# A change to a kernel

A Trainium2 kernel in raw Bass. Each change is traced through the code before it is run; then its result is given, and at the end why.

## The inputs

From the reference program:

~~~python
kernel_name = 'mk_sandwich_d1_jaxref_r8_5b6e8d'
~~~

The reference program's inputs, by name, type and shape:

~~~text
L0_attn_x: float32 [1, 2048, 128]
L0_attn_W_DQ: float32 [128, 32]
L0_attn_W_UQ: float32 [32, 128]
L0_attn_W_QR: float32 [32, 64]
L0_attn_W_DKV: float32 [128, 32]
L0_attn_W_UK: float32 [32, 128]
L0_attn_W_UV: float32 [32, 128]
L0_attn_W_KR: float32 [128, 4]
L0_attn_W_O: float32 [128, 128]
L0_ffn_w1_w: float32 [512, 128]
L0_ffn_w1_s: float32 [512]
L0_ffn_w2_w: float32 [512, 128]
L0_ffn_w2_s: float32 [512]
L0_ffn_h1_w: float32 [512, 512]
L0_ffn_h1_s: float32 [512]
L0_ffn_h2_w: float32 [512, 512]
L0_ffn_h2_s: float32 [512]
L0_ffn_w3_w: float32 [128, 512]
L0_ffn_w3_s: float32 [128]
~~~

## The kernel

This version passes the check below.

~~~python
from contextlib import ExitStack
import numpy as np
import concourse.bass as bass
from concourse import mybir
F32 = mybir.dt.float32
F32R = mybir.dt.float32r
BF16 = mybir.dt.bfloat16
ALU = mybir.AluOpType
ACT = mybir.ActivationFunctionType
S = 2048
D = 128
H, DH, DR = 16, 8, 4
DQK = DH + DR
LAT = 32
HID = 512
MB = HID // 128
TILE = 512
NT = S // TILE
NB = TILE // 128
KB = S // 128
NQ = H // 4
PARTS = 3
ROWS = PARTS * PARTS * DQK
VW = DH + 1
EPS = 1e-5
SCALE = 1.0 / float(np.sqrt(np.float32(DQK)))
HI = float(np.exp(80.0 * SCALE))
LO = float(np.exp(-80.0 * SCALE))
PBUF = 4
SLOTS = 3
def steps():
    out = []
    for t in range(NT):
        blocks = []
        for d in range(NB):
            blocks += [NB * t + d] + [t * d + n for n in range(t)] if DIAG_FIRST else [t * d + n for n in range(t)] + [NB * t + d]
        out += [(t, i, kb, max(0, kb - NB * t) * 128) for i, kb in enumerate(blocks)]
    return out
DIAG_FIRST = True
STEPS = steps()
NSTEP = len(STEPS)
KEYS_USED = [1 + max(s for s, (t, _, kb, _) in enumerate(STEPS) if t == NT - 1 and kb // NB == c) for c in range(NT)]
LAST = [NB * (t + 1) * (t + 2) // 2 for t in range(NT)]
EDGE = 7
EVACUATE, TURN, NORMALISE = 1, 3, 3
LAG = 2
SLOT = [h % SLOTS for h in range(2 * NSTEP)]
SLOT_USED = [max(u for u in range(h - 2 * NSTEP, h) if SLOT[u % (2 * NSTEP)] == SLOT[h]) + 1 for h in range(2 * NSTEP)]
LO_STEPS = (28, 30, 32)
LO_PIECES = len(LO_STEPS) * (NQ - 1)
LO_COLS = -(-(3 + 2 * MB) * HID // (LO_PIECES * 128)) * 128
LNB = 4
LN2_ORDER = [("att", 0), ("ffn", 0), ("att", 1), ("att", 2), ("ffn", 1), ("att", 3), ("ffn", 2), ("ffn", 3)]
LN2_NTH = {what: NT + n for n, what in enumerate(LN2_ORDER)}
LN2_SLOT = {what: (NT + n) % LNB for n, what in enumerate(LN2_ORDER)}
FFN_PLAN = [("h1", 1, 0), ("h1", 2, 0), ("h1", 3, 0), ("gate", 0, 1), ("up", 0, 1), ("gate", 1, 1), ("up", 1, 1), ("h2", 0, 0),
            ("gate", 2, 1), ("up", 2, 1), ("h2", 1, 0), ("gate", 3, 1), ("up", 3, 1), ("h2", 2, 0), ("h2", 3, 0),
            ("h1", 0, 1), ("down", 0, 0)]
FF_BANKS = 6
def ffn_counts():
    signals = {"mm": ("gate", "up", "h1", "h2", "down"), "act": ("gate", "h1", "h2", "down"), "dve": ("gate", "up"),
               "low": ("h1", "h2"), "u": ("up",)}
    at, total = {}, {}
    for kind, tiles in (("first", (1,)), ("mid", (0, 1)), ("last", (0,))):
        for name, stages in signals.items():
            n = 0
            for pos, (stage, m, tile) in enumerate(FFN_PLAN):
                if tile in tiles:
                    n += stage in stages
                    at[kind, name, pos] = n
            total[kind, name] = n
    return at, total
AT, TOTAL = ffn_counts()
def build(nc, x, wdown, wup, table, ident, mask, wo, w12, h12, w3, scales, out):
    with ExitStack() as ctx:
        def sb(name, shape, dt=F32, stack=ctx):
            return stack.enter_context(nc.sbuf_tensor(name, shape, dt))
        def sem(name):
            return ctx.enter_context(nc.semaphore(name))
        x_sb = sb("x_sb", [128, KB, D])
        attn = sb("attn", [128, KB, D])
        id_sb = sb("id_sb", [128, 128])
        wo_sb = sb("wo_sb", [128, D])
        sc_sb = sb("sc_sb", [128, 4 * MB + 1])
        w12h = sb("w12h", [128, 2, HID], F32R)
        h12h = sb("h12h", [128, 2, MB, HID], F32R)
        w3h = sb("w3h", [128, MB, D], F32R)
        w_lo = sb("w_lo", [128, LO_PIECES * LO_COLS], F32R)
        w12l = w_lo[:, 0:2 * HID].rearrange("p (g m) -> p g m", g=2)
        w3l = w_lo[:, 2 * HID:3 * HID].rearrange("p (k m) -> p k m", k=MB)
        h12l = w_lo[:, 3 * HID:11 * HID].rearrange("p (g k m) -> p g k m", g=2, k=MB)
        stat = sb("stat", [128, LNB, NB, 6])
        mv = sb("mv", [128, LNB, NB, 2])
        var_eps = sb("var_eps", [128, LNB, NB])
        rstd = sb("rstd", [128, LNB, NB])
        neg_half = sb("neg_half", [128, NB])
        lo_max = sb("lo_max", [128, LO_PIECES])
        lo_any = sb("lo_any", [128, 1])
        ones_col = sb("ones_col", [128, 1])
        lo_flag = sb("lo_flag", [1, 1])
        half_sc = sb("half_sc", [128, 2, MB])
        split = ExitStack()
        parts = [[sb(f"part{n}{b}", [128, PARTS, TILE], BF16, stack=split) for b in range(2)] for n in range(3)]
        resid = [[sb(f"resid{n}{b}", [128, TILE], stack=split) for b in range(2)] for n in range(3)]
        rope = [sb(f"rope{i}", [128, TILE], stack=split) for i in range(3)]
        split.close()
        x1 = sb("x1", [128, KB, D])
        yb = sb("yb", [128, 2, NB, D])
        attnT = sb("attnT", [128, TILE])
        xn2 = sb("xn2", [128, 2, NB, D])
        xTh = sb("xTh", [128, S], F32R)
        xTl = sb("xTl", [128, S], F32R)
        y_sb = sb("y_sb", [128, TILE])
        acc_sb = sb("acc_sb", [128, TILE])
        rcp = sb("rcp", [128, NB, 4])
        o_y = sb("o_y", [128, NB, D])
        att = ExitStack()
        w_raw = sb("w_raw", [128, 2 * MB * HID], stack=att)
        v_all = sb("v_all", [128, KB, NQ, 4 * VW], stack=att)
        v_quad = sb("v_quad", [128, KB, 4, VW], stack=att)
        k_st = sb("k_st", [ROWS, NT, 4 * TILE], BF16, stack=att)
        q_st = sb("q_st", [ROWS, NT, 4 * TILE], BF16, stack=att)
        msk = sb("msk", [128, 128], stack=att)
        zeros = sb("zeros", [128, NB * 4 * VW], stack=att)
        up_sb = sb("up_sb", [128, 512], F32R, stack=att)
        lo_rows = sb("lo_rows", [128, 1], stack=att)
        proj = ExitStack()
        wd_sb = sb("wd_sb", [128, 3 * 128], stack=proj)
        up_raw = sb("up_raw", [128, 512], stack=proj)
        xn = sb("xn", [128, KB, D], stack=proj)
        xnT = sb("xnT", [128, 2, TILE], stack=proj)
        tab = sb("tab", [128, NT, 2, TILE], stack=proj)
        up_hi = sb("up_hi", [128, 512], F32R, stack=proj)
        c_sb = [sb(f"c{i}_sb", [128, TILE], F32R, stack=proj) for i in range(2)]
        proj.close()
        p_sb = sb("p_sb", [128, PBUF, 4, TILE], stack=att)
        att.close()
        ffn = ExitStack()
        g_h = [sb(f"g{i}h", [128, MB, TILE], F32R, stack=ffn) for i in range(3)]
        g_l = [sb(f"g{i}l", [128, MB, TILE], F32R, stack=ffn) for i in range(3)]
        g_f = [sb(f"gf{i}", [128, TILE], stack=ffn) for i in range(4)]
        t_f = [sb(f"tf{i}", [128, TILE], stack=ffn) for i in range(2)]
        r_f = [sb(f"rf{i}", [128, TILE], stack=ffn) for i in range(2)]
        u_f = [sb(f"uf{i}", [128, TILE], stack=ffn) for i in range(2)]
        ffn.close()
        ps = ctx.enter_context(nc.psum_tensor("ps", [128, 8, TILE], F32))
        B_TR, B_C, B_RA, B_RB, B_QC, B_KC, B_V = 0, 1, 3, 4, 5, 6, 7
        B_ACC = 6
        B_MID = [7, 6, 6, 7]
        B_FLAG, B_XT, B_YT = 6, 6, 7
        qk_dram = [nc.dram_tensor(f"qk_parts{t}", [2, NQ, PARTS, DQK, 4, TILE], BF16).ap() for t in range(NT)]
        x_in = [sem(f"x_in{t}") for t in range(NT)]
        tab_in = [sem(f"tab_in{t}") for t in range(NT)]
        id_in = sem("id_in")
        wd_in = sem("wd_in")
        up_in = sem("up_in")
        late_in = sem("late_in")
        ffnw_in = [sem(f"ffnw_in{i}") for i in range(2)]
        up_split = sem("up_split")
        lo_rows_set = sem("lo_rows_set")
        ffnw_split = sem("ffnw_split")
        filled = sem("filled")
        stats_done = sem("stats_done")
        stats_seen = sem("stats_seen")
        mv_done = sem("mv_done")
        var_ready = sem("var_ready")
        rstd_ready = sem("rstd_ready")
        scales_ready = sem("scales_ready")
        xn_ready = sem("xn_ready")
        tr_done = sem("tr_done")
        xnT_ready = sem("xnT_ready")
        down_done = sem("down_done")
        c_hi = sem("c_hi")
        c_lo = sem("c_lo")
        up_done = sem("up_done")
        v_copied = sem("v_copied")
        rope_mul = sem("rope_mul")
        rope_done = sem("rope_done")
        part0 = [sem(f"part0_{n}") for n in range(3)]
        resid0 = [sem(f"resid0_{n}") for n in range(3)]
        part1 = [sem(f"part1_{n}") for n in range(3)]
        part2 = [sem(f"part2_{n}") for n in range(3)]
        parts_out = [sem(f"parts_out{t}") for t in range(NT)]
        k_in = [sem(f"k_in{t}") for t in range(NT)]
        q_in = [sem(f"q_in{t}") for t in range(NT)]
        v_in = sem("v_in")
        scores_done = sem("scores_done")
        exp_done = sem("exp_done")
        clip_done = sem("clip_done")
        pv_done = sem("pv_done")
        acc_zero = sem("acc_zero")
        acc_out = sem("acc_out")
        accT_done = sem("accT_done")
        rcp_done = sem("rcp_done")
        attn_done = sem("attn_done")
        lo_step = sem("lo_step")
        flag_mm = sem("flag_mm")
        flag_ready = sem("flag_ready")
        at_done = sem("at_done")
        attnT_ready = sem("attnT_ready")
        wo_done = sem("wo_done")
        y_copied = sem("y_copied")
        ln_sub = sem("ln_sub")
        ln_mul = sem("ln_mul")
        x1_ready = sem("x1_ready")
        xn2_sub = sem("xn2_sub")
        xn2_ready = sem("xn2_ready")
        t2_done = sem("t2_done")
        xTh_ready = sem("xTh_ready")
        xTl_ready = sem("xTl_ready")
        ff_mm = sem("ff_mm")
        ff_act = sem("ff_act")
        ff_dve = sem("ff_dve")
        g_low = sem("g_low")
        u_low = sem("u_low")
        uh_ready = sem("uh_ready")
        yT_done = sem("yT_done")
        o_ready = sem("o_ready")
        oy_copied = sem("oy_copied")
        o_out = sem("o_out")
        block = ctx.enter_context(nc.Block())
        DOWNS, UPS = 4, 5
        OUTS = 3 * PARTS
        FILLS = 6
        def run(extra, key):
            for what, *args in extra.get(key, []):
                what(*args)
        def run_between(extra, t, stage, m):
            if isinstance(t, int):
                run(extra, (t, stage, m))
        def ffn_tiles(eng, segment):
            segment(-1, "first", None)
            segment(0, "mid", "first")
            with eng.Fori(1, NT - 1) as t:
                segment(t, "mid", "mid")
            segment(NT - 1, "last", "mid")
        def products(kind):
            return [(pos, stage, m) for pos, (stage, m, _) in enumerate(FFN_PLAN) if (kind, "mm", pos) in AT]
        def base(name, t):
            return 0 if isinstance(t, int) and t < 0 else t * TOTAL["mid", name] + TOTAL["first", name]
        def done(name, t, kind, prev, pos, before=False):
            if not before:
                return base(name, t) + AT[kind, name, pos] if (kind, name, pos) in AT else None
            if prev is None or (prev, name, pos) not in AT:
                return None
            return base(name, t) - (TOTAL[prev, name] - AT[prev, name, pos])
        def gelu_buffer(pos):
            return [p for p, (stage, _, _) in enumerate(FFN_PLAN) if stage in ("h1", "h2")].index(pos) % len(g_f)
        def earlier(stages, pos, step, n_all):
            order = [p for p, (stage, _, _) in enumerate(FFN_PLAN) if stage in stages]
            i = order.index(pos) - step
            return order[i % n_all], i < 0
        def wait(eng, semaphore, value):
            if not isinstance(value, int) or value > 0:
                eng.wait_ge(semaphore, value)
        def quads(eng, step, tail):
            for s in range(EDGE):
                step(0, s)
            with eng.Fori(0, NQ - 1) as q:
                for s in range(EDGE, NSTEP):
                    step(q, s)
                for s in range(EDGE):
                    step(q + 1, s)
            for s in range(EDGE, NSTEP):
                step(NQ - 1, s)
            tail()
        @block.sync
        def _(sp):
            x_t = x.rearrange("o (t n p) d -> t p (o n) d", t=NT, p=128)
            def load_x(t):
                sp.dma_start(x_sb[:, NB * t:NB * (t + 1), :], x_t[t]).then_inc(x_in[t], 16)
            def load_table(t):
                sp.dma_start(tab[:, t, :, :], table[:, :, t * TILE:(t + 1) * TILE].rearrange("g p n -> p g n")).then_inc(tab_in[t], 16)
            load_x(0)
            sp.dma_start(id_sb[:], ident).then_inc(id_in, 16)
            sp.dma_start(wd_sb[:], wdown).then_inc(wd_in, 16)
            sp.dma_start(up_raw[:], wup).then_inc(up_in, 16)
            load_x(1)
            load_table(0)
            load_x(2)
            load_x(3)
            for t in range(1, NT):
                load_table(t)
            sp.dma_start(msk[:], mask).then_inc(late_in, 16)
            sp.dma_start(wo_sb[:], wo).then_inc(late_in, 16)
            sp.dma_start(sc_sb[:], scales).then_inc(late_in, 16)
            def load_q(quad, t):
                src = qk_dram[t][0, bass.ds(quad, 1)].rearrange("o i d h n -> (o i d) (h n)")
                sp.dma_start(q_st[:, t, :], src.unsqueeze(1).to_broadcast([PARTS * DQK, PARTS, 4 * TILE])).then_inc(q_in[t], 16)
            def load_k(quad, t):
                for i in range(PARTS):
                    src = qk_dram[t][1, bass.ds(quad, 1)].rearrange("o j d h n -> (o d) j (h n)")
                    sp.dma_start(k_st[i * PARTS * DQK:(i + 1) * PARTS * DQK, t, :], src).then_inc(k_in[t], 16)
            def load_first(t):
                sp.wait_ge(parts_out[t], 16 * OUTS)
                load_k(0, t)
                load_q(0, t)
            def store_part(t, n, i):
                sp.wait_ge((part0, part1, part2)[i][n], t + 1)
                if n < 2:
                    dst = qk_dram[t][n, :, i, 0:DH]
                else:
                    dst = qk_dram[t][:, :, i, DH:DQK].rearrange("x q d h n -> (x q) d h n")
                sp.dma_start(dst.rearrange("q d h n -> q (d h) n"), parts[n][t % 2][:, i, :]).then_inc(parts_out[t], 16)
            for t in range(NT):
                for n, i in ((0, 0), (1, 0), (0, 1), (1, 1), (2, 0), (0, 2), (1, 2), (2, 1), (2, 2)):
                    store_part(t, n, i)
                if t > 0:
                    load_first(t - 1)
            load_first(NT - 1)
            sp.dma_start(w_raw[:, 0:2 * HID].rearrange("p (g m) -> p g m", g=2), w12.rearrange("g p m -> p g m")).then_inc(ffnw_in[0], 16)
            sp.dma_start(w_raw[:, 2 * HID:2 * HID + MB * D].rearrange("p (k m) -> p k m", k=MB),
                         w3.rearrange("(k p) m -> p k m", p=128)).then_inc(ffnw_in[0], 16)
            sp.wait_ge(ffnw_split, 4)
            sp.dma_start(w_raw[:, :].rearrange("p (g k m) -> p g k m", g=2, k=MB),
                         h12.rearrange("g (k p) m -> p g k m", p=128)).then_inc(ffnw_in[1], 16)
            with sp.Fori(0, NQ - 1) as q:
                for t in range(NT - 1):
                    sp.wait_ge(scores_done, q * (2 * NSTEP) + 2 * LAST[t])
                    load_q(q + 1, t)
                for c in range(NT):
                    sp.wait_ge(scores_done, q * (2 * NSTEP) + 2 * KEYS_USED[c])
                    load_k(q + 1, c)
                load_q(q + 1, NT - 1)
            out_t = out.rearrange("o (n p) d -> p (o n) d", p=128)
            def store(t):
                sp.dma_start(out_t[:, bass.ds(t * NB, NB), :], x1[:, bass.ds(t * NB, NB), :]).then_inc(o_out, 16)
            with sp.Fori(0, NT - 1) as t:
                sp.wait_ge(o_ready, t + 2)
                store(t)
            sp.wait_ge(o_ready, NT + 1)
            store(NT - 1)
            sp.wait_ge(o_out, 16 * NT)
        @block.gpsimd
        def _(pool):
            pool.memset(neg_half[:], -0.5).then_inc(filled, 1)
            pool.memset(v_all[:], 1.0).then_inc(filled, 1)
            pool.memset(zeros[:], 0.0).then_inc(filled, 1)
            pool.memset(ones_col[:], 1.0).then_inc(filled, 1)
            pool.memset(w_lo[:, 11 * HID:].bitcast(F32), 0.0).then_inc(filled, 1)
            pool.wait_ge(filled, 5)
            def inverse_root(nth, slot):
                pool.wait_ge(var_ready, nth + 1)
                pool.tensor_tensor(rstd[:, slot, :], var_eps[:, slot, :], neg_half[:], ALU.pow).then_inc(rstd_ready, 1)
            def last_part(n, t):
                pool.wait_ge(part1[n], t + 1)
                pool.tensor_tensor(parts[n][t % 2][:, 2, :], resid[n][t % 2][:], parts[n][t % 2][:, 1, :],
                                   ALU.subtract).then_inc(part2[n], 1)
            inverse_root(0, 0)
            inverse_root(1, 1)
            pool.wait_ge(up_split, 1)
            pool.tensor_tensor(up_sb[:], up_raw[:], up_hi[:].bitcast(F32), ALU.subtract).then_inc(up_split, 1)
            inverse_root(2, 2)
            inverse_root(3, 3)
            for t in range(NT):
                pool.wait_ge(rope_mul, t + 1)
                wait(pool, resid0[2], t)
                pool.tensor_tensor(rope[2][:], rope[0][:], rope[1][:], ALU.add).then_inc(rope_done, 1)
                for n in range(3):
                    last_part(n, t)
            def v_stage(quad, c):
                return pool.tensor_tensor(v_quad[:, NB * c:NB * (c + 1), :, :].rearrange("p k h v -> p k (h v)"),
                                          v_all[:, NB * c:NB * (c + 1), bass.ds(quad, 1), :].rearrange("p k o v -> p k (o v)"),
                                          zeros[:].rearrange("p (k v) -> p k v", k=NB), ALU.add)
            pool.wait_ge(v_copied, NT)
            for c in range(NT):
                v_stage(0, c).then_inc(v_in, 1)
            raw12 = w_raw[:, 0:2 * HID].rearrange("p (g m) -> p g m", g=2)
            raw3 = w_raw[:, 2 * HID:2 * HID + MB * D].rearrange("p (k m) -> p k m", k=MB)
            rawh = w_raw[:, :].rearrange("p (g k m) -> p g k m", g=2, k=MB)
            pool.wait_ge(ffnw_in[0], 32)
            def hi(dst, src):
                flat = zeros[:, 0:1]
                for _ in range(len(src.shape) - 2):
                    flat = flat.unsqueeze(1)
                pool.tensor_tensor(dst, src, flat.to_broadcast(src.shape), ALU.add).then_inc(ffnw_split, 1)
            hi(w12h[:], raw12)
            hi(w3h[:], raw3)
            pool.wait_ge(ffnw_split, 2)
            pool.tensor_tensor(w12l, raw12, w12h[:].bitcast(F32), ALU.subtract).then_inc(ffnw_split, 1)
            pool.tensor_tensor(w3l, raw3, w3h[:].bitcast(F32), ALU.subtract).then_inc(ffnw_split, 1)
            pool.wait_ge(ffnw_in[1], 16)
            hi(h12h[:], rawh)
            pool.wait_ge(ffnw_split, 5)
            pool.tensor_tensor(h12l, rawh, h12h[:].bitcast(F32), ALU.subtract).then_inc(ffnw_split, 1)
            with pool.Fori(0, NQ - 1) as q:
                for c in range(NT):
                    pool.wait_ge(pv_done, q * NSTEP + KEYS_USED[c])
                    v_stage(q + 1, c).then_inc(v_in, 1)
            def normalised_add(dst, res, src, y, slot, nth, ready):
                pool.tensor_tensor(y, src, mv[:, slot, :, 0:1].to_broadcast([128, NB, D]), ALU.subtract).then_inc(ln_sub, 1)
                pool.wait_ge(ln_sub, nth + 1)
                pool.tensor_tensor(y, y, rstd[:, slot, :].unsqueeze(2).to_broadcast([128, NB, D]), ALU.mult).then_inc(ln_mul, 1)
                pool.wait_ge(ln_mul, nth + 1)
                pool.tensor_tensor(dst, res, y, ALU.add).then_inc(ready, 1)
            def root(what):
                inverse_root(LN2_NTH[what], LN2_SLOT[what])
            def make_x1(t):
                y, blocks = yb[:, t % 2, :, :], slice(NB * t, NB * (t + 1))
                pool.wait_ge(rstd_ready, LN2_NTH["att", t] + 1)
                normalised_add(x1[:, blocks, :], x_sb[:, blocks, :], y, y, LN2_SLOT["att", t], t, x1_ready)
            def make_xn2(t):
                what = ("ffn", t)
                root(what)
                slot, y, src = LN2_SLOT[what], xn2[:, t % 2, :, :], x1[:, NB * t:NB * (t + 1), :]
                pool.wait_ge(rstd_ready, LN2_NTH[what] + 1)
                wait(pool, t2_done, t - 1)
                pool.tensor_tensor(y, src, mv[:, slot, :, 0:1].to_broadcast([128, NB, D]), ALU.subtract).then_inc(xn2_sub, 1)
                pool.wait_ge(xn2_sub, t + 1)
                pool.tensor_tensor(y, y, rstd[:, slot, :].unsqueeze(2).to_broadcast([128, NB, D]), ALU.mult).then_inc(xn2_ready, 1)
            root(("att", 0))
            make_x1(0)
            make_xn2(0)
            root(("att", 1))
            make_x1(1)
            root(("att", 2))
            make_x1(2)
            pool.sem_inc(o_ready, 1)
            between = {(-1, 3): [(make_xn2, 1), (root, ("att", 3)), (make_x1, 3), (root, ("ffn", 2)), (root, ("ffn", 3))]}
            def gpsimd_segment(t, kind, prev):
                if prev == "mid":
                    inverse_root(t + (3 * NT - 1), 0)
                    pool.wait_ge(rstd_ready, t + 3 * NT)
                    pool.wait_ge(oy_copied, t)
                    o = x1[:, bass.ds((t - 1) * NB, NB), :]
                    normalised_add(o, o, o_y[:], o_y[:], 0, t + (NT - 1), o_ready)
                for pos, stage, m in products(kind):
                    if stage == "up":
                        pool.wait_ge(uh_ready, done("u", t, kind, prev, pos))
                        pool.tensor_tensor(g_l[0][:, m, :], u_f[m % 2][:], g_h[0][:, m, :].bitcast(F32), ALU.subtract).then_inc(u_low, 1)
                        if isinstance(t, int):
                            run(between, (t, m))
            ffn_tiles(pool, gpsimd_segment)
            inverse_root(4 * NT - 1, 0)
        @block.scalar
        def _(act):
            def rope_part(n, t):
                if n == 0:
                    act.wait_ge(rope_done, t + 1)
                    act.activation(parts[2][t % 2][:, 0, :], rope[2][:], ACT.Copy).then_inc(part0[2], 1)
                else:
                    second_part(2, t)
            def second_part(n, t):
                act.wait_ge(resid0[n], t + 1)
                act.activation(parts[n][t % 2][:, 1, :], resid[n][t % 2][:], ACT.Copy).then_inc(part1[n], 1)
            def copy_xnT(t):
                act.wait_ge(tr_done, t + 1)
                wait(act, down_done, DOWNS * (t - 1))
                act.activation(xnT[:, t % 2, :], ps[:, B_TR, :], ACT.Copy).then_inc(xnT_ready, 1)
            act.wait_ge(up_in, 16)
            act.wait_ge(lo_rows_set, 2)
            act.activation(up_hi[:], up_raw[:], ACT.Copy, scale=lo_rows[:]).then_inc(up_split, 1)
            copy_xnT(0)
            for t in range(NT):
                for i in range(2):
                    act.wait_ge(down_done, DOWNS * t + i + 1)
                    wait(act, up_done, UPS * t)
                    act.activation(c_sb[i][:], ps[:, B_C + i, :], ACT.Copy).then_inc(c_hi, 1)
                    if t > 0:
                        rope_part(i, t - 1)
                if t + 1 < NT:
                    copy_xnT(t + 1)
                if t > 1:
                    act.wait_ge(parts_out[t - 2], 16 * OUTS)
                for n in range(2):
                    act.wait_ge(up_done, UPS * t + (1, 4)[n])
                    act.activation(parts[n][t % 2][:, 0, :], ps[:, (B_QC, B_KC)[n], :], ACT.Copy).then_inc(part0[n], 1)
                act.wait_ge(up_done, UPS * t + 5)
                act.wait_ge(filled, 2)
                act.activation(v_all[:, NB * t:NB * (t + 1), :, :].rearrange("p n q (h v) -> p n (q h) v", v=VW)[:, :, :, 0:DH],
                               ps[:, B_V, :].rearrange("p (n h v) -> p n h v", n=NB, v=DH), ACT.Copy).then_inc(v_copied, 1)
                for n in range(2):
                    second_part(n, t)
            rope_part(0, NT - 1)
            rope_part(1, NT - 1)
            act.wait_ge(rope_mul, NT)
            act.wait_ge(up_done, UPS * NT)
            def exps(q, s):
                t, nth, kb, c0 = STEPS[s]
                wait(act, pv_done, q * NSTEP + (s - PBUF + 1))
                for half in range(2):
                    h = 2 * s + half
                    act.wait_ge(scores_done, q * (2 * NSTEP) + (h + 1))
                    slot = 2 * SLOT[h]
                    act.activation(p_sb[:, s % PBUF, 2 * half:2 * half + 2, c0:], ps[:, slot:slot + 2, c0:],
                                   ACT.Exp, scale=SCALE).then_inc(exp_done, 1)
            quads(act, exps, lambda: None)
            def evacuate_last():
                act.wait_ge(pv_done, NQ * NSTEP)
                act.wait_ge(accT_done, NQ * NT - 1)
                act.activation(acc_sb[:], ps[:, B_ACC + (NT - 1) % 2, :], ACT.Copy).then_inc(acc_out, 1)
            def ffn_input_hi(t):
                act.wait_ge(t2_done, t + 1)
                act.activation(xTh[:, t * TILE:(t + 1) * TILE], ps[:, B_XT, :], ACT.Copy).then_inc(xTh_ready, 1)
            def copy_attnT(t):
                act.wait_ge(at_done, t + 1)
                act.wait_ge(wo_done, t)
                act.activation(attnT[:], ps[:, B_MID[t], :], ACT.Copy).then_inc(attnT_ready, 1)
            between = {(-1, "gate", 0): [(evacuate_last,)], (-1, "gate", 3): [(copy_attnT, NT - 1)], (0, "h1", 1): [(ffn_input_hi, 1)]}
            act.wait_ge(scales_ready, 1)
            def scalar_segment(t, kind, prev):
                for pos, stage, m in products(kind):
                    if stage == "up":
                        continue
                    act.wait_ge(ff_mm, done("mm", t, kind, prev, pos))
                    bank = ps[:, pos % FF_BANKS, :]
                    if stage == "gate":
                        other, before = earlier(("gate",), pos, 2, MB)
                        used = done("dve", t, kind, prev, other, before)
                        if used is not None:
                            act.wait_ge(ff_dve, used)
                        act.activation(t_f[m % 2][:], bank, ACT.Tanh, scale=half_sc[:, 0, m:m + 1]).then_inc(ff_act, 1)
                    elif stage == "down":
                        if not isinstance(t, int) or t > 0:
                            act.wait_ge(yT_done, t)
                        act.activation(y_sb[:], bank, ACT.Copy, scale=sc_sb[:, 4 * MB:4 * MB + 1]).then_inc(ff_act, 1)
                    else:
                        k, gen = {"h1": (2, 1), "h2": (3, 2)}[stage]
                        other, before = earlier(("h1", "h2"), pos, len(g_f), 2 * MB)
                        used = done("low", t, kind, prev, other, before)
                        if used is not None:
                            act.wait_ge(g_low, used)
                        scale = sc_sb[:, k * MB + m:k * MB + m + 1]
                        act.activation(g_f[gelu_buffer(pos)][:], bank, ACT.Gelu, scale=scale)
                        act.activation(g_h[gen][:, m, :], bank, ACT.Gelu, scale=scale).then_inc(ff_act, 1)
                    run_between(between, t, stage, m)
            ffn_tiles(act, scalar_segment)
        @block.vector
        def _(dve):
            def stats(src, nth, slot):
                for n in range(NB):
                    i = dve.bn_stats(stat[:, slot, n, :], src(n))
                i.then_inc(stats_done, 1)
                dve.wait_ge(stats_done, nth + 1)
                if not isinstance(nth, int):
                    dve.sem_inc(stats_seen, 1)
                for n in range(NB):
                    i = dve.bn_aggr(mv[:, slot, n, :], stat[:, slot, n, :])
                i.then_inc(mv_done, 1)
                dve.wait_ge(mv_done, nth + 1)
                dve.tensor_scalar(var_eps[:, slot, :], mv[:, slot, :, 1], EPS, None, ALU.add).then_inc(var_ready, 1)
            def apply_x(dst, src, nth, slot):
                dve.wait_ge(rstd_ready, nth + 1)
                for n in range(NB):
                    i = dve.tensor_scalar(dst(n), src(n), mv[:, slot, n, 0:1], rstd[:, slot, n:n + 1], ALU.subtract, ALU.mult)
                return i
            def stats_x(t):
                dve.wait_ge(x_in[t], 16)
                stats(lambda n: x_sb[:, NB * t + n, :], t, t)
            def norm_x(t):
                apply_x(lambda n: xn[:, NB * t + n, :], lambda n: x_sb[:, NB * t + n, :], t, t).then_inc(xn_ready, 1)
            def residual(n, t):
                dve.wait_ge(part0[n], t + 1)
                wait(dve, part2[n], t - 1)
                src = ps[:, (B_QC, B_KC)[n], :] if n < 2 else rope[2][:]
                dve.tensor_tensor(resid[n][t % 2][:], src, parts[n][t % 2][:, 0, :], ALU.subtract).then_inc(resid0[n], 1)
            dve.memset(lo_rows[:], 0.0).then_inc(lo_rows_set, 1)
            dve.wait_ge(lo_rows_set, 1)
            for g in (1, 3):
                i = dve.memset(lo_rows[32 * g:32 * g + 32, :], 1.0)
            i.then_inc(lo_rows_set, 1)
            stats_x(0)
            stats_x(1)
            norm_x(0)
            norm_x(1)
            stats_x(2)
            stats_x(3)
            for t in range(NT):
                for i in range(2):
                    dve.wait_ge(c_hi, t * 2 + i + 1)
                    dve.tensor_tensor(c_sb[i][64:128, :], ps[64:128, B_C + i, :], c_sb[i][64:128, :].bitcast(F32),
                                      ALU.subtract).then_inc(c_lo, 1)
                if t > 0:
                    residual(2, t - 1)
                dve.wait_ge(tab_in[t], 16)
                dve.wait_ge(down_done, DOWNS * t + 4)
                dve.wait_ge(up_done, UPS * t + 3)
                wait(dve, rope_done, t)
                dve.tensor_tensor(rope[0][:], ps[:, B_RA, :], tab[:, t, 0, :], ALU.mult)
                dve.tensor_tensor(rope[1][:], ps[:, B_RB, :], tab[:, t, 1, :], ALU.mult).then_inc(rope_mul, 1)
                residual(0, t)
                residual(1, t)
                if t + 2 < NT:
                    norm_x(t + 2)
            dve.wait_ge(resid0[1], NT)
            dve.memset(ps[:, B_ACC, :], 0.0).then_inc(acc_zero, 1)
            residual(2, NT - 1)
            dve.wait_ge(v_copied, NT)
            dve.memset(ps[:, B_ACC + 1, :], 0.0).then_inc(acc_zero, 1)
            dve.wait_ge(late_in, 48)
            dve.tensor_scalar(half_sc[:, 0, :], sc_sb[:, 0:MB], 0.5, None, ALU.mult)
            dve.scalar_tensor_tensor(half_sc[:, 1, :], sc_sb[:, 0:MB], 0.5, sc_sb[:, MB:2 * MB], ALU.mult, ALU.mult).then_inc(scales_ready, 1)
            def clip(q, s, half):
                t, nth, kb, c0 = STEPS[s]
                dve.wait_ge(exp_done, q * (2 * NSTEP) + (2 * s + half + 1))
                p = p_sb[:, s % PBUF, 2 * half:2 * half + 2, :]
                if kb < NB * t:
                    i = dve.tensor_scalar(p, p, LO, HI, ALU.max, ALU.min)
                else:
                    d = p[:, :, c0:c0 + 128]
                    i = dve.scalar_tensor_tensor(d, d, LO, msk[:].unsqueeze(1).to_broadcast([128, 2, 128]), ALU.max, ALU.min)
                    if c0 + 128 < TILE:
                        r = p[:, :, c0 + 128:]
                        i = dve.tensor_scalar(r, r, LO, HI, ALU.max, ALU.min)
                i.then_inc(clip_done, 1)
            def evacuate(q, t):
                dve.wait_ge(pv_done, q * NSTEP + LAST[t])
                wait(dve, accT_done, q * NT + t)
                dve.tensor_copy(acc_sb[:], ps[:, B_ACC + t % 2, :]).then_inc(acc_out, 1)
            def normalise(q, t):
                dve.wait_ge(accT_done, q * NT + (t + 1))
                bank = ps[:, B_ACC + t % 2, :].rearrange("p (n h v) -> p n h v", n=NB, h=4)
                dve.reciprocal(rcp[:], bank[:, :, :, DH]).then_inc(rcp_done, 1)
                dve.wait_ge(rcp_done, q * NT + (t + 1))
                dst = attn[:, NB * t:NB * (t + 1), bass.ds(q * (4 * DH), 4 * DH)].rearrange("p n (h v) -> p n h v", h=4)
                dve.tensor_tensor(dst, bank[:, :, :, 0:DH], rcp[:].unsqueeze(3).to_broadcast([128, NB, 4, DH]), ALU.mult).then_inc(attn_done, 1)
            def largest_lo(q, i):
                dve.wait_ge(ffnw_split, 6)
                n = q * len(LO_STEPS) + i
                dve.tensor_reduce(lo_max[:, bass.ds(n, 1)], w_lo[:, bass.ds(n * LO_COLS, LO_COLS)].bitcast(F32), mybir.AxisListType.X,
                                  ALU.max, apply_absolute_value=True).then_inc(lo_step, 1)
            def all_lo():
                dve.wait_ge(lo_step, LO_PIECES)
                dve.tensor_reduce(lo_any[:], lo_max[:], mybir.AxisListType.X, ALU.max).then_inc(lo_step, 1)
            def any_lo():
                dve.wait_ge(lo_step, LO_PIECES + 1)
                dve.tensor_scalar(lo_any[:], lo_any[:], 0.0, None, ALU.is_gt).then_inc(lo_step, 1)
            def copy_attnT(t):
                dve.wait_ge(at_done, t + 1)
                wait(dve, wo_done, t)
                dve.tensor_copy(attnT[:], ps[:, B_MID[t], :]).then_inc(attnT_ready, 1)
            def take_y(t):
                dve.wait_ge(wo_done, t + 1)
                wait(dve, x1_ready, t - 1)
                dve.tensor_copy(yb[:, t % 2, :, :].rearrange("p n d -> p (n d)"), ps[:, B_MID[t], :]).then_inc(y_copied, 1)
            def stats_att(t):
                dve.wait_ge(y_copied, t + 1)
                stats(lambda n: yb[:, t % 2, n, :], LN2_NTH["att", t], LN2_SLOT["att", t])
            def stats_ffn(t):
                dve.wait_ge(x1_ready, t + 1)
                stats(lambda n: x1[:, t * NB + n, :], LN2_NTH["ffn", t], LN2_SLOT["ffn", t])
            def norm_ffn(t):
                wait(dve, t2_done, t - 1)
                apply_x(lambda n: xn2[:, t % 2, n, :], lambda n: x1[:, t * NB + n, :], LN2_NTH["ffn", t], LN2_SLOT["ffn", t]).then_inc(xn2_ready, 1)
            def ffn_input(t):
                cols = slice(t * TILE, (t + 1) * TILE)
                dve.wait_ge(t2_done, t + 1)
                if t != 1:
                    dve.tensor_copy(xTh[:, cols], ps[:, B_XT, :]).then_inc(xTh_ready, 1)
                dve.wait_ge(xTh_ready, t + 1)
                dve.tensor_tensor(xTl[:, cols], ps[:, B_XT, :], xTh[:, cols].bitcast(F32), ALU.subtract).then_inc(xTl_ready, 1)
            def copy_flag():
                dve.wait_ge(flag_mm, 1)
                dve.tensor_copy(lo_flag[:], ps[0:1, B_FLAG, 0:1]).then_inc(flag_ready, 1)
            vector_extra = {
                (1, 3): [(all_lo,)], (1, 4): [(any_lo,)], (1, 6): [(copy_flag,)], (2, 4): [(copy_attnT, 0)], (2, 6): [(take_y, 0)],
(3, 0): [(stats_att, 0)], (3, 4): [(copy_attnT, 1)], (3, 5): [(stats_ffn, 0)],(3, 6): [(take_y, 1)], (3, 7): [(stats_att, 1)], (3, 9): [(ffn_input, 0)], (3, 11): [(copy_attnT, 2)],(3, 13): [(take_y, 2)], (3, 14): [(stats_att, 2)]}
            def vector_step(q, s):
                t, nth, kb, c0 = STEPS[s]
                for half in range(2):
                    clip(q, s, half)
                if isinstance(q, int) and q == NQ - 1:
                    run(vector_extra, (t, nth))
                elif s in LO_STEPS:
                    largest_lo(q, LO_STEPS.index(s))
                prev = isinstance(q, int) and q == 0
                if s == EVACUATE and not prev:
                    evacuate(q - 1, NT - 1)
                if s == NORMALISE and not prev:
                    normalise(q - 1, NT - 1)
                if t > 0 and nth == EVACUATE:
                    evacuate(q, t - 1)
                if t > 0 and nth == NORMALISE:
                    normalise(q, t - 1)
            quads(dve, vector_step, lambda: None)
            between = {
                (-1, "up", 2): [(normalise, NQ - 1, NT - 1)], (-1, "up", 3): [(stats_ffn, 1)], (-1, "h1", 0): [(take_y, 3), (stats_att, 3)],
                (0, "h1", 1): [(ffn_input, 1)], (0, "h1", 2): [(stats_ffn, 2)], (0, "h1", 3): [(stats_ffn, 3)], (0, "up", 1): [(norm_ffn, 2)],
                (0, "h2", 2): [(ffn_input, 2)], (0, "h2", 3): [(norm_ffn, 3)], (0, "down", 0): [(ffn_input, 3)]}
            def output_stats(t):
                dve.wait_ge(yT_done, t + 1)
                dve.wait_ge(o_ready, t + 1)
                if not isinstance(t, int) or t < NT - 1:
                    dve.tensor_copy(o_y[:].rearrange("p n d -> p (n d)"), ps[:, B_YT, :]).then_inc(oy_copied, 1)
                stats(lambda n: ps[:, B_YT, n * D:(n + 1) * D], t + 3 * NT, 0)
            def vector_segment(t, kind, prev):
                for pos, stage, m in products(kind):
                    bank = ps[:, pos % FF_BANKS, :]
                    if stage == "gate":
                        dve.wait_ge(ff_act, done("act", t, kind, prev, pos))
                        dve.scalar_tensor_tensor(r_f[m % 2][:], t_f[m % 2][:], 1.0, bank, ALU.add, ALU.mult).then_inc(ff_dve, 1)
                    elif stage == "up":
                        dve.wait_ge(ff_mm, done("mm", t, kind, prev, pos))
                        dve.wait_ge(ff_dve, done("dve", t, kind, prev, pos - 1))
                        other, before = earlier(("up",), pos, 2, MB)
                        used = done("u", t, kind, prev, other, before)
                        if used is not None:
                            dve.wait_ge(u_low, used)
                        dve.scalar_tensor_tensor(u_f[m % 2][:], bank, half_sc[:, 1, m:m + 1], r_f[m % 2][:], ALU.mult, ALU.mult).then_inc(ff_dve, 1)
                        dve.wait_ge(ff_dve, done("dve", t, kind, prev, pos))
                        dve.tensor_copy(g_h[0][:, m, :], u_f[m % 2][:]).then_inc(uh_ready, 1)
                    elif stage in ("h1", "h2"):
                        gen = {"h1": 1, "h2": 2}[stage]
                        dve.wait_ge(ff_act, done("act", t, kind, prev, pos))
                        dve.tensor_tensor(g_l[gen][:, m, :], g_f[gelu_buffer(pos)][:], g_h[gen][:, m, :].bitcast(F32),
                                          ALU.subtract).then_inc(g_low, 1)
                    run_between(between, t, stage, m)
                    if pos == 0 and prev == "mid":
                        output_stats(t - 1)
            ffn_tiles(dve, vector_segment)
            output_stats(NT - 1)
            last = slice(NB * (NT - 1), NB * NT)
            apply_x(lambda n: o_y[:, n, :], lambda n: ps[:, B_YT, n * D:(n + 1) * D], 4 * NT - 1, 0).then_inc(ln_mul, 1)
            dve.wait_ge(ln_mul, 2 * NT)
            dve.tensor_tensor(x1[:, last, :], x1[:, last, :], o_y[:], ALU.add).then_inc(o_ready, 1)
        @block.tensor
        def _(pe):
            def transpose4(bank, src):
                for n in range(NB):
                    i = pe.transpose(ps[:, bank, n * 128:(n + 1) * 128], src(n), id_sb[:])
                return i
            def turn_x(t):
                pe.wait_ge(xn_ready, t + 1)
                wait(pe, xnT_ready, t)
                transpose4(B_TR, lambda n: xn[:, NB * t + n, :]).then_inc(tr_done, 1)
            pe.wait_ge(id_in, 16)
            turn_x(0)
            pe.wait_ge(wd_in, 16)
            for t in range(NT):
                pe.wait_ge(xnT_ready, t + 1)
                wait(pe, c_lo, t * 2)
                for i in range(2):
                    pe.matmul(ps[:, B_C + i, :], wd_sb[:, i * 128:(i + 1) * 128], xnT[:, t % 2, :], start=True, stop=True).then_inc(down_done, 1)
                wait(pe, rope_mul, t)
                for i in range(2):
                    pe.matmul(ps[64:128, B_RA + i, :], wd_sb[:, 256 + i * 64:256 + (i + 1) * 64], xnT[:, t % 2, :],
                              start=True, stop=True).then_inc(down_done, 1)
                if t + 1 < NT:
                    turn_x(t + 1)
                pe.wait_ge(up_split, 2)
                pe.wait_ge(c_lo, t * 2 + 1)
                wait(pe, resid0[0], t)
                pe.matmul(ps[:, B_QC, :], up_sb[:, 0:128], c_sb[0][:], start=True, stop=True).then_inc(up_done, 1)
                for i in range(2):
                    pe.matmul(ps[0:64, B_RA + i, :], up_sb[:, 128 + i * 64:128 + (i + 1) * 64], c_sb[0][:],
                              start=True, stop=True).then_inc(up_done, 1)
                pe.wait_ge(c_lo, t * 2 + 2)
                wait(pe, resid0[1], t)
                pe.matmul(ps[:, B_KC, :], up_sb[:, 256:384], c_sb[1][:], start=True, stop=True).then_inc(up_done, 1)
                wait(pe, v_copied, t)
                for n in range(NB):
                    i = pe.matmul(ps[:, B_V, n * 128:(n + 1) * 128], c_sb[1][:, n * 128:(n + 1) * 128], up_sb[:, 384:512], start=True, stop=True)
                i.then_inc(up_done, 1)
            def scores(q, h):
                s, half = h // 2, h % 2
                t, nth, kb, c0 = STEPS[s]
                if nth == 0 and half == 0:
                    pe.wait_ge(q_in[t], (q + 1) * 16)
                if kb == NB * t and half == 0:
                    pe.wait_ge(k_in[t], (q + 1) * (16 * PARTS))
                wait(pe, exp_done, q * (2 * NSTEP) + SLOT_USED[h])
                for j in range(2):
                    head = (2 * half + j) * TILE
                    key = head + (kb % NB) * 128
                    i = pe.matmul(ps[:, 2 * SLOT[h] + j, c0:], k_st[:, kb // NB, key:key + 128],
                                  q_st[:, t, head + c0:head + TILE], start=True, stop=True)
                i.then_inc(scores_done, 1)
            def weigh(q, s):
                t, nth, kb, c0 = STEPS[s]
                if isinstance(q, int) and q == 0 and nth == 0 and t < 2:
                    pe.wait_ge(acc_zero, t + 1)
                pe.wait_ge(clip_done, q * (2 * NSTEP) + (2 * s + 2))
                if kb == NB * t:
                    pe.wait_ge(v_in, q * NT + (t + 1))
                if nth == 0:
                    wait(pe, attn_done, q * NT + (t - 1))
                    if isinstance(q, int) and q == NQ - 1 and t > 1:
                        pe.wait_ge(*{2: (flag_ready, 1), 3: (y_copied, 1)}[t])
                for j in range(4):
                    i = pe.matmul(ps[32 * j:32 * j + VW, B_ACC + t % 2, c0:], v_quad[:, kb, j, :], p_sb[:, s % PBUF, j, c0:],
                                  start=(nth == 0), stop=(nth == NB * (t + 1) - 1))
                i.then_inc(pv_done, 1)
            def turn(q, t):
                pe.wait_ge(acc_out, q * NT + (t + 1))
                transpose4(B_ACC + t % 2, lambda n: acc_sb[:, n * 128:(n + 1) * 128]).then_inc(accT_done, 1)
            def turn_attn(t):
                pe.wait_ge(attn_done, (NQ - 1) * NT + (2, 3, 3, 4)[t])
                transpose4(B_MID[t], lambda n: attn[:, t * NB + n, :]).then_inc(at_done, 1)
            def project(t):
                pe.wait_ge(late_in, 48)
                pe.wait_ge(attnT_ready, t + 1)
                for n in range(NB):
                    i = pe.matmul(ps[:, B_MID[t], n * D:(n + 1) * D], attnT[:, n * 128:(n + 1) * 128], wo_sb[:], start=True, stop=True)
                i.then_inc(wo_done, 1)
            def turn_x1(t, bank_free):
                pe.wait_ge(*bank_free)
                pe.wait_ge(xn2_ready, t + 1)
                transpose4(B_XT, lambda n: xn2[:, t % 2, n, :]).then_inc(t2_done, 1)
            def flag_sum():
                pe.wait_ge(lo_step, LO_PIECES + 2)
                pe.wait_ge(attn_done, (NQ - 1) * NT + 1)
                pe.matmul(ps[0:1, B_FLAG, 0:1], lo_any[:], ones_col[:], start=True, stop=True).then_inc(flag_mm, 1)
            def then(semaphore, value, what, *args):
                pe.wait_ge(semaphore, value)
                what(*args)
            tensor_extra = {
                (1, 6): [(flag_sum,)], (2, 4): [(turn_attn, 0)], (2, 6): [(project, 0)],(3, 4): [(turn_attn, 1)], (3, 6): [(project, 1)],
                (3, 9): [(turn_x1, 0, (y_copied, 2))], (3, 11): [(then, xTl_ready, 1, turn_attn, 2)], (3, 13): [(project, 2)]}
            def tensor_step(q, s):
                first = isinstance(q, int) and q == 0
                scores(q, 2 * s)
                scores(q, 2 * s + 1)
                if s >= LAG:
                    weigh(q, s - LAG)
                elif not first:
                    weigh(q - 1, NSTEP + s - LAG)
                t, nth, _, _ = STEPS[s]
                if s == TURN and not first:
                    turn(q - 1, NT - 1)
                if t > 0 and nth == TURN:
                    turn(q, t - 1)
                if isinstance(q, int) and q == NQ - 1:
                    run(tensor_extra, (t, nth))
            def tensor_tail():
                for s in range(NSTEP - LAG, NSTEP):
                    weigh(NQ - 1, s)
            pe.wait_ge(xnT_ready, NT)
            pe.wait_ge(c_lo, 2 * NT)
            pe.wait_ge(rope_mul, NT)
            pe.wait_ge(resid0[0], NT)
            quads(pe, tensor_step, tensor_tail)
            def product(bank, terms, with_lo):
                n, last = 0, (4 if with_lo else 2) * len(terms) - 1
                for ready, wh, wl, ah, al in terms:
                    if ready is not None:
                        pe.wait_ge(*ready)
                    for w, v in ((wh, ah), (wh, al), (wl, ah), (wl, al))[:4 if with_lo else 2]:
                        i = pe.matmul(ps[:, bank, :], w, v, start=(n == 0), stop=(n == last))
                        n += 1
                i.then_inc(ff_mm, 1)
            between = {
                (-1, "up", 1): [(turn, NQ - 1, NT - 1)], (-1, "up", 3): [(turn_attn, 3)], (-1, "h1", 0): [(project, 3)],
                (0, "h1", 1): [(turn_x1, 1, (y_copied, 3))],
                (0, "h2", 2): [(turn_x1, 2, (xTl_ready, 2))], (0, "down", 0): [(turn_x1, 3, (xTl_ready, 3))]}
            def turn_output(t):
                last = isinstance(t, int) and t == NT - 1
                pe.wait_ge(ff_act, base("act", t) + TOTAL["last" if last else "mid", "act"])
                pe.wait_ge(mv_done, t + 3 * NT)
                transpose4(B_YT, lambda n: y_sb[:, n * 128:(n + 1) * 128]).then_inc(yT_done, 1)
            def tensor_segment(with_lo):
                def segment(t, kind, prev):
                    for pos, stage, m in products(kind):
                        bank = pos % FF_BANKS
                        here = [p for p, _, _ in products(kind) if p < pos and p % FF_BANKS == bank]
                        there = [p for p, _, _ in products(prev) if p % FF_BANKS == bank]
                        if here or there:
                            p = (here or there)[-1]
                            name = "dve" if FFN_PLAN[p][0] in ("gate", "up") else "act"
                            pe.wait_ge({"dve": ff_dve, "act": ff_act}[name], done(name, t, kind, prev, p, not here))
                        else:
                            used = [h for h in range(2 * NSTEP) if SLOT[h] == bank // 2][-1]
                            pe.wait_ge(exp_done, (NQ - 1) * (2 * NSTEP) + (used + 1))
                        cols = slice(m * 128, (m + 1) * 128)
                        low = base("low", t)
                        if stage in ("gate", "up"):
                            g = ("gate", "up").index(stage)
                            tok = bass.ds((t + 1) * TILE, TILE)
                            pe.wait_ge(xTl_ready, t + 2)
                            terms = [(None, w12h[:, g, cols], w12l[:, g, cols], xTh[:, tok], xTl[:, tok])]
                        elif stage == "h1":
                            terms = [((u_low, base("u", t) + (k + 1)) if m == 0 else None, h12h[:, 0, k, cols], h12l[:, 0, k, cols],
                                      g_h[0][:, k, :], g_l[0][:, k, :]) for k in range(MB)]
                        elif stage == "h2":
                            terms = [((g_low, low + k) if m == 0 else None, h12h[:, 1, k, cols], h12l[:, 1, k, cols],
                                      g_h[1][:, k, :], g_l[1][:, k, :]) for k in range(MB)]
                        else:
                            h2 = [p for p, (s, _, _) in enumerate(FFN_PLAN) if s == "h2"]
                            terms = [((g_low, low + AT[kind, "low", h2[k]]), w3h[:, k, :], w3l[:, k, :],
                                      g_h[2][:, k, :], g_l[2][:, k, :]) for k in range(MB)]
                        product(bank, terms, with_lo)
                        run_between(between, t, stage, m)
                        if pos == 0 and prev == "mid":
                            turn_output(t - 1)
                return segment
            pe.wait_ge(flag_ready, 1)
            flag = pe.value_load(lo_flag[0:1, 0:1].bitcast(mybir.dt.int32))
            with pe.If(flag != 0):
                ffn_tiles(pe, tensor_segment(True))
                turn_output(NT - 1)
            with pe.Else():
                ffn_tiles(pe, tensor_segment(False))
                turn_output(NT - 1)
def kernel(L0_attn_x, L0_attn_W_DQ, L0_attn_W_UQ, L0_attn_W_QR, L0_attn_W_DKV, L0_attn_W_UK, L0_attn_W_UV,
           L0_attn_W_KR, L0_attn_W_O, L0_ffn_w1_w, L0_ffn_w1_s, L0_ffn_w2_w, L0_ffn_w2_s, L0_ffn_h1_w, L0_ffn_h1_s,
           L0_ffn_h2_w, L0_ffn_h2_s, L0_ffn_w3_w, L0_ffn_w3_s):
    import concourse.bacc as bacc
    from concourse.bass_utils import run_bass_kernel_spmd
    a = np.asarray
    content = np.arange(H * DH).reshape(NQ, 4, DH).transpose(0, 2, 1).reshape(-1)
    rope = np.arange(H * DR).reshape(NQ, 4, DR).transpose(0, 2, 1).reshape(-1)
    dim = rope % DR
    uq, qr, uk, kr = a(L0_attn_W_UQ), a(L0_attn_W_QR), a(L0_attn_W_UK), a(L0_attn_W_KR)
    wup = np.concatenate([uq[:, content], qr[:, rope], qr[:, rope ^ 1], uk[:, content], a(L0_attn_W_UV)], axis=1)
    inv = np.float32(10000.0) ** (-np.arange(0, DR, 2, dtype=np.float32) / np.float32(DR))
    angle = (np.arange(S, dtype=np.float32)[:, None] * inv).T.astype(np.float64)
    cos = np.repeat(np.cos(angle), 2, axis=0)
    sin = np.repeat(np.sin(angle), 2, axis=0) * np.array([-1.0, 1.0, -1.0, 1.0])[:, None]
    arrays = {
        "x": a(L0_attn_x),
        "wdown": np.concatenate([np.tile(a(L0_attn_W_DQ), (1, 4)), np.tile(a(L0_attn_W_DKV), (1, 4)), kr[:, dim], kr[:, dim ^ 1]], axis=1),
        "wup": np.tile(wup, (4, 1)),
        "table": np.stack([np.tile(cos[dim], (2, 1)), np.tile(sin[dim], (2, 1))]).astype(np.float32),
        "ident": np.eye(128, dtype=np.float32),
        "mask": np.where(np.arange(128)[None, :] >= np.arange(128)[:, None], np.float32(HI), np.float32(0)),
        "wo": a(L0_attn_W_O),
        "w12": np.stack([a(L0_ffn_w1_w).T, a(L0_ffn_w2_w).T]),
        "h12": np.stack([a(L0_ffn_h1_w).T, a(L0_ffn_h2_w).T]),
        "w3": a(L0_ffn_w3_w).T,
"scales": np.concatenate([a(v).reshape(-1, 128) for v in (L0_ffn_w1_s, L0_ffn_w2_s, L0_ffn_h1_s, L0_ffn_h2_s, L0_ffn_w3_s)]).T,
    }
    nc = bacc.Bacc("TRN2", target_bir_lowering=False, num_devices=1)
    ins, args = {}, {}
    for name, v in arrays.items():
        v = np.ascontiguousarray(v)
        ins["in_" + name] = v
        args[name] = nc.dram_tensor("in_" + name, v.shape, F32, kind="ExternalInput").ap()
    args["out"] = nc.dram_tensor("out", (1, S, D), F32, kind="ExternalOutput").ap()
    build(nc, **args)
    r = run_bass_kernel_spmd(nc, [ins], core_ids=[0])
    return r.results[0]["out"]
~~~

## The check

Each version is built for the chip and then run in the instruction-level simulator with its race detector on. The run must end, and the outputs must be finite and agree with the reference within bounds. A version can fail by a data race, a semaphore race, a deadlock, NaN or inf, wrong values, a read of memory that it has not written, or a refusal by the build. The simulator fills memory that was never written with NaN and refuses most reads of bytes that still belong to an earlier tile. The race detector takes semaphore waits and drains, with what follows from them, as order. Queue order serves between TensorE's matmuls and transposes, except in the row-tile case below; on another engine it does not order a compute instruction's write after an earlier compute instruction's read, whatever the distance. It also counts as data races, when nothing orders them, two engines on one PSUM bank and 32-partition quadrant, reads included; two matmuls from different row tiles of one tiling mode into one bank and quadrant; and two Pool instructions in which different Q7 cores both read or both write the same 16 partitions, the cores being counted from each operand's start partition. A wait on an engine's compute instruction covers its earlier compute instructions. Most reads of SBUF or PSUM bytes last written under another tensor's name are refused, padding included.

## Change 1, to the kernel above

~~~diff
--- before.py
+++ after.py
@@ -654,7 +654,7 @@
                 dve.tensor_copy(lo_flag[:], ps[0:1, B_FLAG, 0:1]).then_inc(flag_ready, 1)
             vector_extra = {
                 (1, 3): [(all_lo,)], (1, 4): [(any_lo,)], (1, 6): [(copy_flag,)], (2, 4): [(copy_attnT, 0)], (2, 6): [(take_y, 0)],
-(3, 0): [(stats_att, 0)], (3, 4): [(copy_attnT, 1)], (3, 5): [(stats_ffn, 0)],(3, 6): [(take_y, 1)], (3, 7): [(stats_att, 1)], (3, 9): [(ffn_input, 0)], (3, 11): [(copy_attnT, 2)],(3, 13): [(take_y, 2)], (3, 14): [(stats_att, 2)]}
+(3, 0): [(stats_att, 0)], (3, 4): [(copy_attnT, 1)], (3, 5): [(stats_ffn, 0)],(3, 6): [(take_y, 1)], (3, 7): [(stats_att, 1)], (3, 9): [(ffn_input, 0)], (3, 11): [(copy_attnT, 2)],(3, 13): [(take_y, 2)]}
             def vector_step(q, s):
                 t, nth, kb, c0 = STEPS[s]
                 for half in range(2):
@@ -672,7 +672,7 @@
                     evacuate(q, t - 1)
                 if t > 0 and nth == NORMALISE:
                     normalise(q, t - 1)
-            quads(dve, vector_step, lambda: None)
+            quads(dve, vector_step, lambda: stats_att(2))
             between = {
                 (-1, "up", 2): [(normalise, NQ - 1, NT - 1)], (-1, "up", 3): [(stats_ffn, 1)], (-1, "h1", 0): [(take_y, 3), (stats_att, 3)],
                 (0, "h1", 1): [(ffn_input, 1)], (0, "h1", 2): [(stats_ffn, 2)], (0, "h1", 3): [(stats_ffn, 3)], (0, "up", 1): [(norm_ffn, 2)],
~~~

### Trace

1. Hunk 1 removes key `(3, 14): [(stats_att, 2)]` from `vector_extra`. It touches the DVE issue order, `yb[:, 0]`, slot `LN2_SLOT["att", 2]` of `stat`/`mv`/`var_eps`, and the semaphores `stats_done`, `mv_done`, `var_ready`. Hunk 2 changes the DVE tail passed to `quads` from `lambda: None` to `lambda: stats_att(2)`. It touches the same objects.

2. How far does the call move? `steps()` gives 4(t+1) blocks per t: 4+8+12+16 = 40, so `NSTEP` is 40 and t=3 covers s=24..39. Key (3,14) is s=38. `quads` ends with `for s in range(EDGE, NSTEP): step(NQ - 1, s)` and then `tail()`. The old order was clips 38, stats, clips 39. The new order is clips 38, clips 39, stats. No (3,15) key exists, so only the clips of s=39 are crossed. The tail is called without arguments outside the Fori, once, which suits the lambda.

3. Is the numbering still in order? `LN2_NTH` gives att0=4, ffn0=5, att1=6, att2=7, ffn1=8. DVE runs `stats_att(0)` at (3,0), `stats_ffn(0)` at (3,5), `stats_att(1)` at (3,7), then the tail with nth 7, then `stats_ffn(1)` at (-1,"up",3) with nth 8. Its waits `stats_done` 8 and `mv_done` 8 are met by its own increments alone, and `var_ready` reaches 8. Every increment of the three comes from DVE in the same sequence, so no different increment can meet a wait.

4. Can clips 39 wait on something that needs `var_ready` 8? They wait for `exp_done` 3*80+79 and 3*80+80. ACT needs `scores_done` to those counts and `pv_done` 3*40+36. PE step 39 issues its scores after step 38. The PE extras before it are `turn_x1(0)` (`xn2_ready` 1), `turn_attn(2)` and `project(2)` (`attnT_ready` 3, from DVE at (3,11)). Pool supplies `xn2_ready` 1 in `make_xn2(0)`, ahead of `root(("att", 2))`. `weigh(3,37)` needs only clips 37. The K, Q and V loads for quad 3 were issued on other conditions. No cycle forms here.

5. Does Pool's later wait close a cycle? Pool sits at `root(("att", 2))` until `var_ready` 8, then runs `make_x1(2)` and enters its first segment. DVE reaches the tail before any FFN instruction, and the tail's only foreign-looking wait, `y_copied` 3, was raised by DVE's own `take_y(2)` at (3,13). `stats_ffn(1)` needs `x1_ready` 2, which Pool raises before that root. This closes too.

6. Who overwrites `yb[:, 0]` while the later stats read it? `take_y(2)` wrote it and the `y_copied` 3 wait orders that write. `take_y(3)` uses `yb[:, 1]`. The in-place subtract of `make_x1(2)` waits `rstd_ready` 8, which follows `var_ready` 8, raised after the `mv_done` 8 wait. The reads are ordered before that write.

7. Slot 3: (4+3)%4 = 3. Its earlier users are `stats_x(3)` and `norm_x(3)`. Pool's read of `var_eps` slot 3 is closed by `rstd_ready` 4, waited in `norm_x(3)`; the DVE reads by later DVE waits on DVE completions such as `stats_done` 5. The next user is `stats_ffn(3)`, nth 11, which waits `x1_ready` 4, after Pool's reads of `mv` slot 3 in `make_x1(2)`. Slot 0, taken by `stats_ffn(1)`, is guarded by `x1_ready` 2 as before.

8. Lost transitive order: `clip_done` 320*... is corrected: the count is 3*80+80 = 320. PE's wait for 320 used to cover stats_att(2) and no longer does. What leaned on it? `weigh(3,39)`, `pv_done` 160, ACT's `evacuate_last` and the FFN writes over `p_sb`, `msk` and `w_raw`. The stats touch only `yb`, `stat`, `mv` and `var_eps`, all allocated outside `att` and `ffn`; no PE or ACT instruction writes them from here on. That closes.

9. Lost order on DVE: the old self-waits at s=38 did not cover clips 39. At the tail, `stats_done` 8 comes after clips 39 and covers them, so the first `r_f` write over the closed `att` region is at least as well ordered. The Trainium skill's VectorE page says the DRAIN does not make a same-engine read-after-write safe; inside `stats` the semaphore waits stand between `bn_stats`, `bn_aggr` and the add.

10. PSUM: the stats read SBUF only. `take_y(2)` on bank 6 and its `y_copied` increment stay put, so `turn_x1(1)` with `(y_copied, 3)` is unchanged. Clips 39 read no PSUM.

11. Arithmetic is identical and no operand is new. The riskiest access is the later read of `yb[:, 0]` against Pool's in-place write, closed by `pool.wait_ge(rstd_ready, LN2_NTH["att", t] + 1)` behind `var_ready` 8. No fault was found; the forecast is a pass.

Verdict before the run: it passes the check (chance of passing: 96 in 100).

### Result

The version passed the check.

## Why change 1 passed

A near version deadlocked:

~~~text
DeadlockException: Deadlock detected!
simulate(): machine quiescent with 53 timeline(s) still parked — deadlock:
  core 0 I-1186: parked on SemWait { wait: SyncWait { sync_type: semaphore, id: 159, ant_name: Some("scores_done"), wait_mode: sem_ge_imm, wait_value: Some(299), wait_reg: None }, receive_overhead_ns: 8 }
  core 0 I-2235: parked on SemWait { wait: SyncWait { sync_type: semaphore, id: 171, ant_name: Some("at_done"), wait_mode: sem_ge_imm, wait_value: Some(2), wait_reg: None }, receive_overhead_ns: 11 }
[cut]
~~~

From that version to this one:

~~~diff
--- before.py
+++ after.py
@@ -655,5 +655,5 @@
             vector_extra = {
                 (1, 3): [(all_lo,)], (1, 4): [(any_lo,)], (1, 6): [(copy_flag,)], (2, 4): [(copy_attnT, 0)], (2, 6): [(take_y, 0)],
-(3, 0): [(stats_att, 0)], (3, 3): [(copy_attnT, 1)], (3, 5): [(stats_ffn, 0)],(3, 6): [(take_y, 1)], (3, 7): [(stats_att, 1)], (3, 9): [(ffn_input, 0)], (3, 10): [(copy_attnT, 2)],(3, 12): [(take_y, 2)], (3, 13): [(stats_att, 2)]}
+(3, 0): [(stats_att, 0)], (3, 4): [(copy_attnT, 1)], (3, 5): [(stats_ffn, 0)],(3, 6): [(take_y, 1)], (3, 7): [(stats_att, 1)], (3, 9): [(ffn_input, 0)], (3, 11): [(copy_attnT, 2)],(3, 13): [(take_y, 2)]}
             def vector_step(q, s):
                 t, nth, kb, c0 = STEPS[s]
@@ -673,5 +673,5 @@
                 if t > 0 and nth == NORMALISE:
                     normalise(q, t - 1)
-            quads(dve, vector_step, lambda: None)
+            quads(dve, vector_step, lambda: stats_att(2))
             between = {
                 (-1, "up", 2): [(normalise, NQ - 1, NT - 1)], (-1, "up", 3): [(stats_ffn, 1)], (-1, "h1", 0): [(take_y, 3), (stats_att, 3)],
@@ -806,5 +806,5 @@
             tensor_extra = {
                 (1, 6): [(flag_sum,)], (2, 4): [(turn_attn, 0)], (2, 6): [(project, 0)],(3, 4): [(turn_attn, 1)], (3, 6): [(project, 1)],
-                (3, 10): [(turn_x1, 0, (y_copied, 2))], (3, 11): [(then, xTl_ready, 1, turn_attn, 2)], (3, 13): [(project, 2)]}
+                (3, 9): [(turn_x1, 0, (y_copied, 2))], (3, 11): [(then, xTl_ready, 1, turn_attn, 2)], (3, 13): [(project, 2)]}
             def tensor_step(q, s):
                 first = isinstance(q, int) and q == 0
~~~

The move holds because `stats_att(2)` waits only for things DVE raised itself. `take_y(2)` at `(3, 13)` brings `y_copied` to 3, and its `stats_done` 8 and `mv_done` 8 are DVE's own. Clips 39 need nothing behind `var_ready` 8, since Pool raises `xn2_ready` 1 before `root(("att", 2))`. Pool's in-place subtract on `yb[:, 0]` waits `rstd_ready` 8, behind `var_ready` 8.

The near version shows what entry placement can break. There `(3, 3): [(copy_attnT, 1)]` waited for `at_done` 2 inside `run(vector_extra, (t, nth))`, which stands before `if t > 0 and nth == NORMALISE:`. PE raises `at_done` 2 in `turn_attn(1)`, which waits `attn_done` 12 + 3 = 15, and the fifteenth increment is `normalise(3, 2)`, later in that same DVE step. PE had issued the scores of step 28 (240 + 58 = 298), so the wait for 299, the first half of step 29, fits ACT. The message prints both waits but not the engines or PE's own wait; the assignment is inferred from the code.

With the entry at `(3, 4)`, `normalise(3, 2)` comes first. The rule comes from the code: an in-order queue must not wait on something that depends on its own later instruction.

On a chip. No chip run of this version is shown, and a pass in the simulator leaves that open.

The trace in hindsight. Steps 4 to 6 decided it: no cycle through clips 39 or Pool, and the read of `yb[:, 0]` stays ordered before the subtract. Step 4 is false by omission: "The PE extras before it are `turn_x1(0)`", `turn_attn(2)` and `project(2)`; `tensor_extra` has eight keys, five of them at t=3, and `turn_attn(1)` and `project(1)` are left out. `turn_attn(1)` is where the near version stuck. In this version its `attn_done` 15 comes from DVE step 27, before `copy_attnT(1)` at step 28, so the conclusion stands. The other counts recompute correctly. The pass settles in the simulator the doubts about a cycle and about the order lost from `clip_done` 320.

To carry over. When a helper moves between steps of an in-order queue, follow each wait in it, and in its neighbours on the table line, back to the increment. Check that none depends on a later instruction of the same step, such as a `normalise` placed after the extras.
